# A change to a kernel

A Trainium2 kernel in raw Bass. Each change is traced through the code before it is run; then its result is given, and at the end why.

## The inputs

From the reference program:

~~~python
kernel_name = 'mk_xattn_ffn_d2_seqx_r8_f35d84'
~~~

The reference program's inputs, by name, type and shape:

~~~text
x: float32 [32, 128, 128]
ctx_1024: float32 [32, 77, 128]
L0_xattn_Wq: float32 [128, 128]
L0_xattn_bq: float32 [128]
L0_xattn_Wk: float32 [128, 128]
L0_xattn_bk: float32 [128]
L0_xattn_Wv: float32 [128, 128]
L0_xattn_bv: float32 [128]
L0_xattn_Wo: float32 [128, 128]
L0_xattn_bo: float32 [128]
L0_ffn_Wg: float32 [128, 16]
L0_ffn_w1: float32 [16, 128, 512]
L0_ffn_w2: float32 [16, 512, 128]
L1_ffn_W_up: float32 [512, 128]
L1_ffn_W_down: float32 [128, 512]
L1_ffn_W_q: float32 [512, 128]
L1_ffn_keys: float32 [4, 64, 2, 64]
L1_ffn_down_embed: float32 [512, 128]
L1_ffn_up_embed: float32 [512, 128]
~~~

## The kernel

This version passes the check below. Parts that the changes do not touch are left out, as marked.

~~~python
from contextlib import ExitStack
import numpy as np
import concourse.bass as bass
from concourse import mybir
F32 = mybir.dt.float32
BF16 = mybir.dt.bfloat16
U32 = mybir.dt.uint32
ALU = mybir.AluOpType
ACT = mybir.ActivationFunctionType
AXX = mybir.AxisListType.X
P = 128
D = 128
NT = 32
BT = 4
NB = NT // BT
NI = NB // 2
TK = 77
HEADS_A = 16
DH = D // HEADS_A
KJ = TK // HEADS_A
KA = KJ * HEADS_A
NE = 16
CAP = NT * P // NE
F = 512
FC = F // P
NBUF = 4
HP = 4
NK = 64
TOP = 8
PE_N = 512
XI = PE_N // NK
LATE = 4
SUMS = TOP + (TOP - 1) * LATE
DENSE = XI * NK
WIDE = DENSE + SUMS
HD = 1
EPS = 1e-5
MASKED = -1e30
DUMP = NT * P
class Steps:
    def __init__(self, eng, sem):
        self.eng, self.sem, self.n = eng, sem, 0
    def turn(self):
        self.eng.sem_clear(self.sem)
        self.n = 0
    def mark(self, ins):
        ins.then_inc(self.sem, 1)
        self.n += 1
        return self.n
    def need(self, n):
        self.eng.wait_ge(self.sem, n)
    def __call__(self, ins):
        self.need(self.mark(ins))
def program(nc, a):
    with ExitStack() as ctx:
        def sb(name, shape, dt=F32):
            return ctx.enter_context(nc.sbuf_tensor(f"{name}_sb", shape, dt))
        def sem(name):
            return ctx.enter_context(nc.semaphore(name))
        bank = [ctx.enter_context(nc.psum_tensor(f"bank{n}", [P, 512], F32)) for n in range(8)]
        two = range(2)
# ... lines 62 to 66 left out
        before = sb("before", [P, P], BF16)
# ... lines 68 to 152 left out
        tail = [sb(f"tail{p}", [P, 1]) for p in two]
        w_t = [sb(f"w_t{p}", [P, FC, P]) for p in two]
        wts_a, wts_d, wts_z, ctx_in = sem("wts_a"), sem("wts_d"), sem("wts_z"), sem("ctx_in")
        held = sem("held")
        consts, pool_steps, dve_steps = sem("consts"), sem("pool_steps"), sem("dve_steps")
# ... lines 158 to 160 left out
        (stat_ready, rstd_ready, xn_ready, xnt_mm, xnt_ready, kv_mm, km_ready, vm_ready, g_mm, g_ready, u_mm, u_ready,
         sc_mm, shift_ready, exp_ready, attn_ready, at_mm, at_ready, o_mm, x1_ready, xh_ready, xht_mm, xht_ready,
         lg_mm, lshift_ready, lexp_ready, oh_ready, carry_ready, loc_mm, loc_read, rows_ready) = map(sem, (
            "stat_ready rstd_ready xn_ready xnt_mm xnt_ready kv_mm km_ready vm_ready g_mm g_ready u_mm u_ready "
            "sc_mm shift_ready exp_ready attn_ready at_mm at_ready o_mm x1_ready xh_ready xht_mm xht_ready "
            "lg_mm lshift_ready lexp_ready oh_ready carry_ready loc_mm loc_read rows_ready").split())
        xh_free = sem("xh_free")
        scattered = [sem(f"scattered{p}") for p in two]
        w_in = [sem(f"w_in{b}") for b in range(NBUF)]
        xe_in = [sem(f"xe_in{b}") for b in range(NBUF)]
        xet_mm, xet_ready, h_mm, h_lo, h_hi, y_mm, y_ready = map(sem, "xet_mm xet_ready h_mm h_lo h_hi y_mm y_ready".split())
        y_out = [sem(f"y_out{p}") for p in two]
        made_row_ready = sem("made_row_ready")
        gathered = [sem(f"gathered{p}") for p in two]
        (x2_ready, cstat_ready, crstd_ready, cxn_ready, cxnt_mm, cxnt_ready, csc_mm, cmax_ready, cexp_ready, cpt_mm,
         cpt_ready, co_mm, x3_ready) = map(sem, (
            "x2_ready cstat_ready crstd_ready cxn_ready cxnt_mm cxnt_ready csc_mm cmax_ready cexp_ready cpt_mm "
            "cpt_ready co_mm x3_ready").split())
        (down_mm, xt3_mm, xt3_ready, cxh_ready, sim_mm, sim_ready, score_mm, score_ready, up_mm, h1_ready, near_ready, vv_ready,
         best_ready, bexp_ready, pp_ready, masked_ready, weigh_dve, weigh_pool, silu_ready, tail_ready, wt_mm, wt_ready,
         out_mm, x4_ready) = map(sem, (
            "down_mm xt3_mm xt3_ready cxh_ready sim_mm sim_ready score_mm score_ready up_mm h1_ready near_ready vv_ready "
            "best_ready bexp_ready pp_ready masked_ready weigh_dve weigh_pool silu_ready tail_ready wt_mm wt_ready "
            "out_mm x4_ready").split())
        xt_in = [sem(f"xt_in{p}") for p in two]
        stored = [sem(f"stored{p}") for p in two]
        block = ctx.enter_context(nc.Block())
        def load_expert(eng, e, b):
            eng.dma_start(w1[b][:, :], a["w1"][bass.ds(e, 1), :, :].rearrange("o m f -> m (o f)")).then_inc(w_in[b], 16)
            eng.dma_start(w2[b][:, :, :], a["w2"][bass.ds(e, 1), :, :].rearrange("o (c f) m -> f (o c) m", c=FC)
                          ).then_inc(w_in[b], 16)
        x_rows = a["x"].rearrange("b t d -> t b d")
        out_rows = a["out"].rearrange("b t d -> t b d")
        def begin(eng, sems, by=1):
            for s in sems:
                eng.sem_inc(s, by)
        def hold(eng, s, value):
            eng.wait_ge(s, value)
            eng.sem_inc(held, 1)
        @block.sync
        def _(sp):
            begin(sp, (*x_in, *xe_in, *y_out, *xt_in), 16)
            for t, name in ((wk_t, "wk_t"), (wv_t, "wv_t"), (wq, "wq"), (wo_t, "wo_t")):
                sp.dma_start(t[:, :], a[name]).then_inc(wts_a, 16)
            with sp.Fori(0, NI) as i:
                for p in two:
                    sp.wait_ge(x_in[p], 16 + 32 * i)
                    sp.dma_start(x_all[:, bass.ds(i * 2 * BT + p * BT, BT), :],
                                 x_rows[:, bass.ds(i * 2 * BT + p * BT, BT), :]).then_inc(x_in[p], 16)
                    sp.dma_start(ctx_t[:, bass.ds(i * 2 * BT + p * BT, BT), :],
                                 a["ctx_t"][:, bass.ds(i * 2 * BT + p * BT, BT), :]).then_inc(x_in[p], 16)
            for p in two:
                sp.wait_ge(scattered[p], 16 * BT * NI)
            def experts(i, more):
                for b in range(NBUF):
                    sp.wait_ge(xe_in[b], 16 + 16 * i)
                    sp.wait_ge(xet_mm, 1 + NBUF * i)
                    sp.dma_start(xe[b][:, :, :],
                                 a["slots"][bass.ds(i * NBUF * CAP + b * CAP, CAP), :].rearrange("(s p) d -> p s d", p=P)
                                 ).then_inc(xe_in[b], 16)
                for b in range(NBUF):
                    sp.wait_ge(y_ready, 1 + NBUF * i + b + 1)
                    sp.dma_start(a["made"][bass.ds(i * NBUF * CAP + b * CAP, CAP), :].rearrange("(s p) d -> p s d", p=P),
                                 ye[b % 2][:, :, :]).then_inc(y_out[b % 2], 16)
                    if more:
                        load_expert(sp, i * NBUF + NBUF + b, b)
            with sp.Fori(0, NE // NBUF - 1) as i:
                experts(i, True)
            experts(NE // NBUF - 1, False)
            def load_d(i):
                for p in two:
                    sp.wait_ge(up_mm, 1 + 2 * i)
                    sp.wait_ge(xt_in[p], 16 + 16 * i)
                    sp.dma_start(xt[p][:, :], x3_t[:, bass.ds(i * 2 + p, 1), :].rearrange("d o t -> d (o t)")
                                 ).then_inc(xt_in[p], 16)
            def store_d(i):
                for p in two:
                    sp.wait_ge(x4_ready, 1 + 2 * i + p + 1)
                    sp.dma_start(out_rows[:, bass.ds(i * 2 + p, 1), :],
                                 x_all[:, bass.ds(i * 2 + p, 1), :]).then_inc(stored[p], 16)
            sp.wait_ge(xt3_ready, 1 + NB)
            load_d(0)
            load_d(1)
            with sp.Fori(2, NT // 2) as i:
                load_d(i)
                store_d(i - 2)
            store_d(NT // 2 - 2)
            store_d(NT // 2 - 1)
            for p in two:
                sp.wait_ge(stored[p], 16 * (NT // 2))
        @block.gpsimd
        def _(pool):
            begin(pool, (xh_free,))
            step = Steps(pool, pool_steps)
            step(pool.memset(ident[:, :], 0.0))
# ... lines 256 to 277 left out
            step(pool.iota(iota_e[:, :], [[1, NE]], 0, 0, True))
            step(pool.iota(dump_row[:, :], [[P, NT]], DUMP, 1, True))
            step(pool.memset(carry[:, :], 0.0))
            pool.nop().then_inc(consts, 1)
            pool.wait_ge(zeroed, 64)
            def root(ready, dst, src, done):
                pool.wait_ge(*ready)
                pool.tensor_tensor(dst, src, minus_half[:, 0:BT], ALU.pow).then_inc(done, 1)
            with pool.Fori(0, NI) as i:
# ... lines 287 to 290 left out
                for p in two:
                    hold(pool, rows_ready, 2 * i + p + 1)
                    for t in range(BT):
                        pool.indirect_dma_start(out=a["slots"], out_offset=bass.IndirectOffsetOnAxis(
                            ap=scatter_row[p][:, t:t + 1], axis=0), in_=xh[p][:, t, :], in_offset=None
                        ).then_inc(scattered[p], 16)
                for p in two:
# ... lines 298 to 301 left out
            def gathers(i):
                for p in two:
                    pool.wait_ge(x2_ready, 1 + 2 * i)
                    pool.tensor_copy(made_row[p][:, :], gather_row[:, bass.ds(i * 2 * BT + p * BT, BT)]).then_inc(made_row_ready, 1)
                    hold(pool, made_row_ready, 2 * i + p + 1)
                    for t in range(BT):
                        pool.indirect_dma_start(out=yg[p][:, t, :], out_offset=None, in_=a["made"],
                                                in_offset=bass.IndirectOffsetOnAxis(
                            ap=made_row[p][:, t:t + 1], axis=0)
                        ).then_inc(gathered[p], 16)
            def roots_c(i, after):
                for q in two:
                    root((cstat_ready, 4 * i + after + q + 1),
                         rstd[q][:, :],
                         (ve3 if after else ve)[q][:, :], crstd_ready)
# ... lines 317 to 323 left out
            def sums(i):
                for p in two:
                    pool.wait_ge(near_ready, 2 * i + p + 1)
                    pool.tensor_tensor(vv[p][:, :, 0:DENSE].rearrange("p h (i j) -> p h i j", i=XI),
                                       near[p][:, :, 2 * TOP:3 * TOP].unsqueeze(3).broadcast_to([P, HP, XI, NK]),
                                       sim_y[p][:, :, :].unsqueeze(2).broadcast_to([P, HP, XI, NK]),
                                       ALU.add).then_inc(vv_ready, 1)
            def weigh_p(j):
                for p in two:
                    pool.wait_ge(score_ready, 1 + 2 * j + p + 1)
                    pool.wait_ge(masked_ready, 2 * j + p + 1)
                    pool.tensor_tensor(pp[p][:, HD:HP, :], pp[p][:, HD:HP, :],
                                       score[p][:, :].unsqueeze(1).broadcast_to([P, HP - HD, WIDE]),
                                       ALU.mult).then_inc(weigh_pool, 1)
            sums(0)
            with pool.Fori(1, NT // 2) as i:
                weigh_p(i - 1)
                sums(i)
            weigh_p(NT // 2 - 1)
        @block.scalar
        def _(act):
            begin(act, (xht_ready, at_ready, xet_ready, cpt_ready, wt_ready, score_ready, h1_ready, xt3_ready))
            for t, src in ((bq[:, :], a["bq"].rearrange("(e o) -> e o", o=1)), (bk[:, :], a["bk"].rearrange("(e o) -> e o", o=1)),
                           (bv[:, :], a["bv"].rearrange("(e o) -> e o", o=1)), (wg[:, :], a["wg"]),
                           (bo_rows[:, :], a["bo"].rearrange("(o e) -> o e", o=1).broadcast_to([KA, D]))):
                act.dma_start(t, src).then_inc(wts_a, 16)
            act.dma_start(wq1[:, :, :], a["w_q"].rearrange("(c q) d -> q c d", q=P)).then_inc(wts_z, 16)
            act.dma_start(keys1[:, :, :], a["keys"]).then_inc(wts_z, 16)
            for b in range(NBUF):
                load_expert(act, b, b)
            act.dma_start(ctx_nat[:, :, :], a["ctx"].rearrange("b k d -> k b d")).then_inc(ctx_in, 16)
            for t, src in ((w_up_t[:, :], a["w_up_t"]), (w_down_t[:, :, :], a["w_down_t"].rearrange("(c i) d -> i c d", c=FC)),
                           (down_t[:, :], a["down_t"]), (up_e[:, :, :], a["up_e"].rearrange("(c i) d -> i c d", c=FC))):
                act.dma_start(t, src).then_inc(wts_d, 16)
            def copy(done, dst, src):
                act.activation(dst, src, ACT.Copy).then_inc(done, 1)
            with act.Fori(0, NI) as i:
                def each(ready, work, k=1):
                    for p in two:
                        act.wait_ge(ready, 2 * i + p + 1)
                        work(p)
                each(xnt_mm, lambda p: copy(xnt_ready, xn_t[p][:, :, :], bank[4 * p + 2][:, :].rearrange("p (b t) -> p b t", b=BT)))
                def g_out(p):
                    act.activation(gk[p][:, :, :], bank[4 * p + 1][:, 0:BT * KA].rearrange("p (b k) -> p b k", b=BT), ACT.Copy)
                    copy(g_ready, ck[p][:, :, :], bank[4 * p + 1][0:1, BT * KA:2 * BT * KA].rearrange("p (b k) -> p b k", b=BT))
                each(g_mm, g_out)
                each(shift_ready, lambda p: act.activation(attn[p][:, :, :], attn[p][:, :, :], ACT.Exp, scale=DH ** -0.5
                                                           ).then_inc(exp_ready, 1))
                each(at_mm, lambda p: copy(at_ready, attn_t[p][:, :, :], bank[4 * p + 3][0:KA, :].rearrange("p (b t) -> p b t", b=BT)))
                each(xht_mm, lambda p: copy(xht_ready, xn_t[p][:, :, :], bank[4 * p + 2][:, :].rearrange("p (b t) -> p b t", b=BT)))
                each(lshift_ready, lambda p: act.activation(lexp[p][:, :, :], lexp[p][:, :, :], ACT.Exp).then_inc(lexp_ready, 1))
            with act.Fori(0, NE // NBUF) as i:
                def slots_out(b):
                    act.wait_ge(h_mm, 1 + NBUF * i + max(b - 1, 0))
                    act.wait_ge(xet_mm, 1 + NBUF * i + b + 1)
                    copy(xet_ready, xe_t[b % 2][:, :], bank[b % 2][:, 0:CAP])
                def relu_lo(b):
                    act.wait_ge(y_mm, 1 + NBUF * i + max(b - 1, 0))
                    act.wait_ge(h_mm, 1 + NBUF * i + b + 1)
                    act.activation(he[b % 2][:, 0:2, :], bank[2 + 2 * (b % 2)][:, :].rearrange("p (c s) -> p c s", c=2),
                                   ACT.Relu).then_inc(h_lo, 1)
# ... lines 385 to 390 left out
            with act.Fori(0, NI) as i:
                def each(ready, work):
                    for p in two:
                        act.wait_ge(ready, 2 * i + p + 1)
                        work(p)
                each(cxnt_mm, lambda p: copy(cxnt_ready, xn_t[p][:, :, :], bank[4 * p][:, :].rearrange("p (b t) -> p b t", b=BT)))
                def exps(p):
                    for t in range(BT):
                        ins = act.activation(sc[p][:, t, :], sc[p][:, t, :], ACT.Exp, bias=cmax[p][:, t:t + 1],
                                             accum_out=csum[p][:, t:t + 1])
                    ins.then_inc(cexp_ready, 1)
                each(cmax_ready, exps)
                each(cpt_mm, lambda p: copy(cpt_ready, p_t[p][:, :, :], bank[4 * p + 2][0:TK, :].rearrange("p (b t) -> p b t", b=BT)))
                each(xt3_mm, lambda p: copy(xt3_ready, x3_t[:, bass.ds(i * 2 * BT + p * BT, BT), :],
                                            bank[4 * p][:, :].rearrange("p (b t) -> p b t", b=BT)))
            def front(i):
                for p in two:
                    act.wait_ge(sim_mm, 2 * i + p + 1)
                    both = bank[4 * p + 1][:, :].rearrange("p (s h k) -> p s h k", s=2, h=HP)
                    act.activation(sim_x[p][:, :, 2 * TOP:], both[:, 0], ACT.Copy)
                    copy(sim_ready, sim_y[p][:, :, :], both[:, 1])
                for p in two:
                    act.wait_ge(up_mm, 1 + 2 * i + p + 1)
                    act.wait_ge(down_mm, 1 + 2 * i)
                    act.activation(h1[p][:, :, :], bank[4 * p][:, :].rearrange("p (c t) -> p c t", c=FC), ACT.Silu
                                   ).then_inc(h1_ready, 1)
            def silus(j, p):
                act.wait_ge(weigh_dve, 2 * j + p + 1)
                act.activation(pp[p][:, 0:HD, :], pp[p][:, 0:HD, :], ACT.Silu)
                act.wait_ge(weigh_pool, 2 * j + p + 1)
                for h in range(HD, HP):
                    ins = act.activation(pp[p][:, h, :], pp[p][:, h, :], ACT.Silu, scale=bsum[p][:, h:h + 1])
                ins.then_inc(silu_ready, 1)
            def score_out(i, p):
                act.wait_ge(score_mm, 2 * i + p + 1)
                act.activation(score[p][:, 0:PE_N], bank[4 * p + 2][:, :], ACT.Copy)
                copy(score_ready, score[p][:, PE_N:WIDE], bank[4 * p + 2][:, PE_N - 1:PE_N].broadcast_to([P, SUMS]))
            def weights_out(j, p):
                act.wait_ge(wt_mm, 2 * j + p + 1)
                copy(wt_ready, w_t[p][:, :, :], bank[4 * p + 1][:, :].rearrange("p (c t) -> p c t", c=FC))
            def exps(i, p):
                act.wait_ge(best_ready, 2 * i + p + 1)
                act.activation(bexp[p][:, :, :], best[p][:, :, :], ACT.Exp).then_inc(bexp_ready, 1)
                act.wait_ge(vv_ready, 2 * i + p + 1)
                act.activation(pp[p][:, :, :], vv[p][:, :, :], ACT.Exp).then_inc(pp_ready, 1)
            def turn(i, j):
                if i is not None:
                    front(i)
                for p in two:
                    if j is not None:
                        silus(j, p)
                    if i is not None:
                        score_out(i, p)
                for p in two:
                    if j is not None:
                        weights_out(j, p)
                    if i is not None:
                        exps(i, p)
            turn(0, None)
            with act.Fori(1, NT // 2) as i:
                turn(i, i - 1)
            turn(None, NT // 2 - 1)
        @block.tensor
        def _(pe):
            begin(pe, (xet_mm, h_mm, y_mm, up_mm, down_mm))
            pe.wait_ge(consts, 1)
            pe.wait_ge(wts_z, 32)
            for s in two:
                for h in range(HP):
                    c, lo = s * 2 + h // 2, (h % 2) * NK
                    ins = pe.matmul(bank[6 + h % 2][:, c * NK:(c + 1) * NK], wq1[lo:lo + NK, c, :],
                                    keys1[lo:lo + NK, c, :], start=True, stop=True, skip_group_check=True)
                    ins.then_inc(z_mm, 1)
            pe.wait_ge(z_ready, 2)
            pe.wait_ge(wts_a, 16 * 9)
            pe.wait_ge(consts, 2)
            with pe.Fori(0, NI) as i:
                def turn(p):
                    return 2 * i + p + 1
                for p in two:
                    pe.wait_ge(x_in[p], 16 + 32 * i + 32)
                    pe.wait_ge(loc_read, 1 + 2 * i)
                    kv = bank[4 * p][:, :].rearrange("p (v b k) -> p v b k", v=2, b=BT)
                    pe.matmul(kv[:, 0], wk_t[:, :], ctx_t[:, bass.ds(i * 2 * BT + p * BT, BT), 0:KA], start=True, stop=True)
                    pe.matmul(kv[:, 1], wv_t[:, :], ctx_t[:, bass.ds(i * 2 * BT + p * BT, BT), 0:KA], start=True, stop=True).then_inc(kv_mm, 1)
                for p in two:
                    pe.wait_ge(xn_ready, turn(p))
                    pe.wait_ge(xht_ready, 1 + 2 * i)
                    for t in range(BT):
                        ins = pe.transpose(bank[4 * p + 2][:, t * P:(t + 1) * P], xn[p][:, t, :], ident[:, :])
                    ins.then_inc(xnt_mm, 1)
                for p in two:
                    pe.wait_ge(km_ready, turn(p))
                    pe.wait_ge(x1_ready, 1 + 2 * i)
                    kf = km[p][:, :, :].rearrange("p b k -> p (b k)")
                    pe.matmul(bank[4 * p + 1][:, 0:BT * KA], wq[:, :], kf, start=True, stop=True)
                    pe.matmul(bank[4 * p + 1][0:1, BT * KA:2 * BT * KA], bq[:, :], kf, start=True, stop=True).then_inc(g_mm, 1)
                for p in two:
                    pe.wait_ge(vm_ready, turn(p))
                    pe.wait_ge(at_ready, 1 + 2 * i)
                    for t in range(BT):
                        ins = pe.matmul(bank[4 * p + 3][0:KA, t * D:(t + 1) * D], vm[p][:, t, :], wo_t[:, :], start=True, stop=True)
# ... lines 493 to 508 left out
                for p in two:
                    pe.wait_ge(at_ready, 1 + turn(p))
                    for t in range(BT):
                        ins = pe.matmul(bank[4 * p + 1][:, t * D:(t + 1) * D], attn_t[p][:, t, :], uv[p][:, t, :], start=True, stop=True)
# ... lines 513 to 518 left out
                for p in two:
                    pe.wait_ge(xht_ready, 1 + turn(p))
                    for t in range(BT):
                        ins = pe.matmul(bank[4 * p][:, t * NE:(t + 1) * NE], xn_t[p][:, t, :], wg[:, :], start=True, stop=True)
                    ins.then_inc(lg_mm, 1)
                for p in two:
# ... lines 525 to 527 left out
                    for t in range(BT - 1):
                        left = BT - 1 - t
                        pe.matmul(o[:, (t + 1) * NE:].rearrange("p (b e) -> p b e", b=left), ones_bf[:, :],
                                  onehot[p][:, t:t + 1, :].broadcast_to([P, left, NE]), start=False, stop=False)
                    pe.wait_ge(carry_ready, 1 + 2 * i + p)
                    pe.matmul(o.rearrange("p (b e) -> p b e", b=BT), ones_bf[:, :],
                              carry[:, :].unsqueeze(1).broadcast_to([P, BT, NE]), start=False, stop=True).then_inc(loc_mm, 1)
            pe.wait_ge(loc_read, 1 + NB)
            with pe.Fori(0, NE // NBUF) as i:
                def slots_t(b):
                    pe.wait_ge(xe_in[b], 16 + 16 * i + 16)
                    pe.wait_ge(xet_ready, 1 + NBUF * i + max(b - 1, 0))
                    for s in two:
                        ins = pe.transpose(bank[b % 2][:, s * P:(s + 1) * P], xe[b][:, s, :], ident[:, :])
                    ins.then_inc(xet_mm, 1)
                def hidden(b):
                    pe.wait_ge(w_in[b], 32 * i + 32)
                    pe.wait_ge(xet_ready, 1 + NBUF * i + b + 1)
                    for c in range(FC):
                        ins = pe.matmul(bank[2 + 2 * (b % 2) + c // 2][:, (c % 2) * CAP:(c % 2 + 1) * CAP],
                                        w1[b][:, c * P:(c + 1) * P], xe_t[b % 2][:, :], start=True, stop=True)
                    ins.then_inc(h_mm, 1)
                def make(b):
                    pe.wait_ge(h_lo, NBUF * i + b + 1)
                    pe.wait_ge(h_hi, NBUF * i + b + 1)
                    pe.wait_ge(y_ready, 1 + NBUF * i + max(b - 1, 0))
                    for s in two:
                        for c in range(FC):
                            ins = pe.matmul(bank[6 + b % 2][:, s * D:(s + 1) * D], he[b % 2][:, c, s * P:(s + 1) * P],
                                            w2[b][:, c, :], start=c == 0, stop=c == FC - 1)
                    ins.then_inc(y_mm, 1)
                slots_t(0)
                slots_t(1)
                hidden(0)
                hidden(1)
                for b in range(2, NBUF):
                    slots_t(b)
                    make(b - 2)
                    hidden(b)
                make(NBUF - 2)
                make(NBUF - 1)
            pe.wait_ge(y_ready, 1 + NE)
            pe.wait_ge(ctx_in, 16)
            with pe.Fori(0, NI) as i:
                def turn(p):
                    return 2 * i + p + 1
                for p in two:
                    pe.wait_ge(cxn_ready, turn(p))
                    pe.wait_ge(xt3_ready, 1 + 2 * i)
                    for t in range(BT):
                        ins = pe.transpose(bank[4 * p][:, t * P:(t + 1) * P], xn[p][:, t, :], ident[:, :])
# ... lines 579 to 589 left out
                        ins = pe.transpose(bank[4 * p + 2][0:TK, t * P:(t + 1) * P], sc[p][:, t, :], ident[:, :])
                    ins.then_inc(cpt_mm, 1)
                for p in two:
                    pe.wait_ge(cpt_ready, 1 + turn(p))
                    pe.wait_ge(x3_ready, 1 + 2 * i)
                    for t in range(BT):
                        ins = pe.matmul(bank[4 * p + 3][:, t * D:(t + 1) * D], p_t[p][:, t, :],
                                        ctx_nat[:, bass.ds(i * 2 * BT + p * BT + t, 1), :].rearrange("k o d -> k (o d)"),
                                        start=True, stop=True)
                    ins.then_inc(co_mm, 1)
                for p in two:
                    pe.wait_ge(cxh_ready, turn(p))
                    for t in range(BT):
                        ins = pe.transpose(bank[4 * p][:, t * P:(t + 1) * P], xh[p][:, t, :], ident[:, :])
                    ins.then_inc(xt3_mm, 1)
            pe.wait_ge(xt3_ready, 1 + NB)
            pe.wait_ge(x3_ready, 1 + NB)
            pe.wait_ge(wts_d, 64)
            def front(i):
                for p in two:
                    pe.wait_ge(xt_in[p], 32 + 16 * i)
                    pe.wait_ge(wt_ready, 1 + 2 * i - 2 * (i is not FIRST))
                    pe.matmul(bank[4 * p + 1][:, :], xt[p][:, :], z1[:, :], start=True, stop=True).then_inc(sim_mm, 1)
                for p in two:
                    pe.wait_ge(score_ready, 1 + 2 * i)
                    pe.matmul(bank[4 * p + 2][:, :], xt[p][:, :], down_t[:, :], start=True, stop=True).then_inc(score_mm, 1)
                for p in two:
                    pe.wait_ge(h1_ready, 1 + 2 * i)
                    for c in range(FC):
                        ins = pe.matmul(bank[4 * p][:, c * P:(c + 1) * P], w_up_t[:, c * P:(c + 1) * P], xt[p][:, :],
                                        start=True, stop=True)
                    ins.then_inc(up_mm, 1)
            def down(j):
                for p in two:
                    pe.wait_ge(h1_ready, 1 + 2 * j + p + 1)
                    pe.wait_ge(x4_ready, 1 + 2 * j)
                    for c in range(FC):
                        ins = pe.matmul(bank[4 * p + 3][:, 0:D], h1[p][:, c, :], w_down_t[:, c, :], start=c == 0, stop=False)
                    ins.then_inc(down_mm, 1)
            def back(i, j):
                for p in two:
                    if i is not None:
                        pe.wait_ge(sim_ready, 2 * i + p + 1)
                    pe.wait_ge(tail_ready, 2 * j + p + 1)
                    for c in range(FC):
                        for h in range(HP):
                            ins = pe.matmul(bank[4 * p + 1][:, c * P:(c + 1) * P], pp[p][:, h, c * P:(c + 1) * P], ident[:, :],
                                            is_transpose=True, start=h == 0, stop=h == HP - 1)
                    ins.then_inc(wt_mm, 1)
                for p in two:
                    pe.wait_ge(wt_ready, 1 + 2 * j + p + 1)
                    for c in range(FC):
                        ins = pe.matmul(bank[4 * p + 3][:, 0:D], w_t[p][:, c, :], up_e[:, c, :], start=False, stop=c == FC - 1)
                    ins.then_inc(out_mm, 1)
            FIRST = 0
            front(FIRST)
            with pe.Fori(1, NT // 2) as i:
                down(i - 1)
                front(i)
                back(i, i - 1)
            down(NT // 2 - 1)
            back(None, NT // 2 - 1)
        @block.vector
        def _(dve):
            begin(dve, (loc_read, x1_ready, carry_ready, y_ready, x3_ready, x4_ready, x2_ready))
            step = Steps(dve, dve_steps)
            def blk(i, p):
                return bass.ds(i * 2 * BT + p * BT, BT)
            def tile(i, p, t):
                return bass.ds(i * 2 * BT + p * BT + t, 1)
            def x_tile(i, p, t):
                return x_all[:, tile(i, p, t), :].rearrange("p o d -> p (o d)")
            def statistics(i, p, done, ve):
                for t in range(BT):
                    ins = dve.bn_stats(bn[p][:, t, :], x_tile(i, p, t))
                step(ins)
                for t in range(BT):
                    ins = dve.bn_aggr(mv[p][:, t, :], bn[p][:, t, :])
                step(ins)
                dve.tensor_scalar(ve[p][:, :], mv[p][:, :, 1], EPS, None, ALU.add).then_inc(done, 1)
            def normalise(i, p, dst, done):
                for t in range(BT):
                    ins = dve.tensor_scalar(dst[:, t, :], x_tile(i, p, t), mv[p][:, t, 0:1], rstd[p][:, t:t + 1],
                                            ALU.subtract, ALU.mult)
                ins.then_inc(done, 1)
# ... lines 675 to 680 left out
            with dve.Fori(0, NI) as i:
                step.turn()
                def turn(p):
                    return 2 * i + p + 1
# ... lines 685 to 717 left out
                for p in two:
                    dve.wait_ge(o_mm, turn(p))
                    dve.tensor_tensor(x_all[:, blk(i, p), :], x_all[:, blk(i, p), :],
                                      bank[4 * p + 1][:, :].rearrange("p (b d) -> p b d", b=BT), ALU.add).then_inc(x1_ready, 1)
                    hold(dve, x1_ready, 1 + turn(p))
                    statistics(i, p, stat_ready, ve)
                for p in two:
# ... lines 725 to 741 left out
                for p in two:
                    dve.wait_ge(oh_ready, turn(p))
                    dve.wait_ge(loc_mm, turn(p))
                    step(dve.tensor_reduce(ohsum[:, :], onehot[p][:, :, :].rearrange("p b e -> p e b"), AXX, ALU.add))
                    dve.tensor_tensor(carry[:, :], carry[:, :], ohsum[:, :], ALU.add).then_inc(carry_ready, 1)
                    dve.wait_ge(carry_ready, 1 + turn(p))
                    dve.tensor_tensor(place[p][:, :, :], onehot[p][:, :, :],
                                      bank[4 * p][:, 256:256 + BT * NE].rearrange("p (b e) -> p b e", b=BT),
                                      ALU.mult).then_inc(loc_read, 1)
                    dve.wait_ge(loc_read, 1 + turn(p))
                    step(dve.tensor_reduce(loc[p][:, :], place[p][:, :, :], AXX, ALU.add))
                    step(dve.tensor_scalar(valid[p][:, :], loc[p][:, :], float(CAP), None, ALU.is_lt))
                    step(dve.tensor_scalar(loc[p][:, :], loc[p][:, :], float(CAP - 1), None, ALU.min))
                    step(dve.scalar_tensor_tensor(out=slot[p][:, :], in0=eidx[p][:, :], scalar=float(CAP), in1=loc[p][:, :],
                                                  op0=ALU.mult, op1=ALU.add))
# ... lines 757 to 765 left out
            with dve.Fori(0, NE // NBUF) as i:
                def relu_hi(b):
                    dve.wait_ge(y_mm, 1 + NBUF * i + max(b - 1, 0))
                    dve.wait_ge(h_mm, 1 + NBUF * i + b + 1)
                    dve.tensor_scalar(he[b % 2][:, 2:4, :], bank[3 + 2 * (b % 2)][:, :].rearrange("p (c s) -> p c s", c=2),
                                      0.0, None, ALU.max).then_inc(h_hi, 1)
                def rows_out(b):
                    dve.wait_ge(y_mm, 1 + NBUF * i + b + 1)
                    dve.wait_ge(y_out[b % 2], 16 + 32 * i + 16 * (b // 2))
                    dve.tensor_copy(ye[b % 2][:, :, :], bank[6 + b % 2][:, 0:CAP].rearrange("p (s d) -> p s d", s=2)
                                    ).then_inc(y_ready, 1)
                relu_hi(0)
                relu_hi(1)
# ... lines 779 to 783 left out
            with dve.Fori(0, NI) as i:
                step.turn()
                def turn(p):
                    return 2 * i + p + 1
                for p in two:
                    dve.wait_ge(gathered[p], 16 * BT * i + 16 * BT)
                    for t in range(BT):
                        ins = dve.scalar_tensor_tensor(out=x_tile(i, p, t), in0=yg[p][:, t, :], scalar=gate[:, tile(i, p, t)],
                                                       in1=x_tile(i, p, t), op0=ALU.mult, op1=ALU.add)
                    ins.then_inc(x2_ready, 1)
                    hold(dve, x2_ready, 1 + turn(p))
                    statistics(i, p, cstat_ready, ve)
                for p in two:
# ... lines 797 to 806 left out
                    dve.wait_ge(cexp_ready, turn(p))
                    step(dve.reciprocal(csum[p][:, :], csum[p][:, :]))
                for p in two:
                    dve.wait_ge(co_mm, turn(p))
                    for t in range(BT):
                        ins = dve.scalar_tensor_tensor(out=x_tile(i, p, t), in0=bank[4 * p + 3][:, t * D:(t + 1) * D],
                                                       scalar=csum[p][:, t:t + 1], in1=x_tile(i, p, t), op0=ALU.mult, op1=ALU.add)
                    ins.then_inc(x3_ready, 1)
                    hold(dve, x3_ready, 1 + turn(p))
                    statistics(i, p, cstat_ready, ve3)
                for p in two:
                    dve.wait_ge(crstd_ready, 4 * i + 2 + p + 1)
                    normalise(i, p, xh[p], cxh_ready)
            def masks(j):
                for p in two:
                    dve.wait_ge(bexp_ready, 2 * j + p + 1)
                    step(dve.tensor_reduce(bsum[p][:, :], bexp[p][:, :, :], AXX, ALU.add))
                    summed = step.mark(dve.reciprocal(bsum[p][:, :], bsum[p][:, :]))
                for p in two:
                    dve.wait_ge(pp_ready, 2 * j + p + 1)
                    for h in range(HP):
                        ins = dve.scalar_tensor_tensor(out=pp[p][:, h, :], in0=vv[p][:, h, :], scalar=best[p][:, h, TOP - 1:TOP],
                                                       in1=pp[p][:, h, :], op0=ALU.is_ge, op1=ALU.mult)
                    ins.then_inc(masked_ready, 1)
                step.need(summed)
                for p in two:
                    dve.wait_ge(masked_ready, 2 * j + p + 1)
                    dve.wait_ge(score_ready, 1 + 2 * j + p + 1)
                    for h in range(HD):
                        ins = dve.scalar_tensor_tensor(out=pp[p][:, h, :], in0=pp[p][:, h, :], scalar=bsum[p][:, h:h + 1],
                                                       in1=score[p][:, :], op0=ALU.mult, op1=ALU.mult)
                    ins.then_inc(weigh_dve, 1)
            def tails(j, p):
                dve.wait_ge(silu_ready, 2 * j + p + 1)
                step(dve.tensor_reduce(tail[p][:, :], pp[p][:, :, DENSE:WIDE], mybir.AxisListType.XY, ALU.add))
                dve.tensor_tensor(pp[p][:, 0, PE_N - 1:PE_N], pp[p][:, 0, PE_N - 1:PE_N], tail[p][:, :], ALU.add
                                  ).then_inc(tail_ready, 1)
            def tops(i, p):
                hold(dve, sim_ready, 2 * i + p + 1)
                for h in range(HP):
                    ins = dve.max(sim_x[p][:, h, TOP:2 * TOP], sim_x[p][:, h, 2 * TOP + XI:])
                others = step.mark(ins)
                for h in range(HP):
                    ins = dve.max(top_y[p][:, h, :], sim_y[p][:, h, :])
                step.need(others)
                for h in range(HP):
                    ins = dve.max(sim_x[p][:, h, 0:TOP], sim_x[p][:, h, TOP:2 * TOP + XI])
                step(ins)
                step(dve.tensor_tensor(most[p][:, :], sim_x[p][:, :, 0], top_y[p][:, :, 0], ALU.add))
                near_n = dve.tensor_tensor(near[p][:, :, :], sim_x[p][:, :, 0:3 * TOP],
                                           most[p][:, :].unsqueeze(2).broadcast_to([P, HP, 3 * TOP]), ALU.subtract)
                near_n.then_inc(near_ready, 1)
                dve.wait_ge(near_ready, 2 * i + p + 1)
                for dst, at in ((pair[p][:, :, :], 0), (vv[p][:, :, DENSE:WIDE], TOP)):
                    dve.tensor_tensor(dst[:, :, 0:TOP], near[p][:, :, at:at + 1].broadcast_to([P, HP, TOP]), top_y[p][:, :, :], ALU.add)
                    ins = dve.tensor_tensor(dst[:, :, TOP:SUMS].rearrange("p h (r c) -> p h r c", c=LATE),
                                            near[p][:, :, at + 1:at + TOP].unsqueeze(3).broadcast_to([P, HP, TOP - 1, LATE]),
                                            top_y[p][:, :, 0:LATE].unsqueeze(2).broadcast_to([P, HP, TOP - 1, LATE]), ALU.add)
                step(ins)
                for h in range(HP):
                    ins = dve.max(best[p][:, h, :], pair[p][:, h, :])
                ins.then_inc(best_ready, 1)
            def turn(i, j):
                step.turn()
                if j is not None:
                    masks(j)
                for p in two:
                    if i is not None:
                        tops(i, p)
                    if j is not None:
                        tails(j, p)
                if j is not None:
                    for p in two:
                        dve.wait_ge(out_mm, 2 * j + p + 1)
                        xs = x_all[:, bass.ds(2 * j + p, 1), :].rearrange("p o d -> p (o d)")
                        dve.tensor_tensor(xs, xs, bank[4 * p + 3][:, 0:D], ALU.add).then_inc(x4_ready, 1)
            turn(0, None)
            with dve.Fori(1, NT // 2) as i:
                turn(i, i - 1)
            turn(None, NT // 2 - 1)
def kernel(**inputs):
    from concourse import bacc
    from concourse.bass_utils import run_bass_kernel_spmd
    i = {name: np.asarray(value) for name, value in inputs.items()}
    keys = i["L1_ffn_keys"].transpose(2, 0, 3, 1)
    keys = keys.reshape(2, HP // 2, 2 * NK, NK).reshape(HP, P, NK).transpose(1, 0, 2)
    arrays = {
        "x": i["x"], "ctx": i["ctx_1024"], "ctx_t": i["ctx_1024"].transpose(2, 0, 1),
        "wq": i["L0_xattn_Wq"], "wk_t": i["L0_xattn_Wk"].T, "wv_t": i["L0_xattn_Wv"].T, "wo_t": i["L0_xattn_Wo"].T,
        "bq": i["L0_xattn_bq"], "bk": i["L0_xattn_bk"], "bv": i["L0_xattn_bv"], "bo": i["L0_xattn_bo"],
        "wg": i["L0_ffn_Wg"], "w1": i["L0_ffn_w1"], "w2": i["L0_ffn_w2"],
        "w_up_t": i["L1_ffn_W_up"].T, "w_down_t": i["L1_ffn_W_down"].T, "w_q": i["L1_ffn_W_q"], "keys": keys,
# ... lines 899 to 902 left out
    args = {name: nc.dram_tensor(name, value.shape, F32, kind="ExternalInput").ap() for name, value in arrays.items()}
    args["out"] = nc.dram_tensor("out", (NT, P, D), F32, kind="ExternalOutput").ap()
    args["slots"] = nc.dram_tensor("slots", (DUMP + NT * P, D), F32, kind="Internal").ap()
    args["made"] = nc.dram_tensor("made", (NE * CAP, D), F32, kind="Internal").ap()
# ... lines 907 to 909 left out
~~~

## The check

Each version is built for the chip and then run in the instruction-level simulator with its race detector on. The run must end, and the outputs must be finite and agree with the reference within bounds. A version can fail by a data race, a semaphore race, a deadlock, NaN or inf, wrong values, a read of memory that it has not written, or a refusal by the build. The simulator fills memory that was never written with NaN and refuses most reads of bytes that still belong to an earlier tile.

## Change 1, to the kernel above

~~~diff
--- before.py
+++ after.py
@@ -342,7 +342,7 @@
             weigh_p(NT // 2 - 1)
         @block.scalar
         def _(act):
-            begin(act, (xht_ready, at_ready, xet_ready, cpt_ready, wt_ready, score_ready, h1_ready, xt3_ready))
+            begin(act, (xht_ready, at_ready, xet_ready, cpt_ready, score_ready, h1_ready, xt3_ready))
             for t, src in ((bq[:, :], a["bq"].rearrange("(e o) -> e o", o=1)), (bk[:, :], a["bk"].rearrange("(e o) -> e o", o=1)),
                            (bv[:, :], a["bv"].rearrange("(e o) -> e o", o=1)), (wg[:, :], a["wg"]),
                            (bo_rows[:, :], a["bo"].rearrange("(o e) -> o e", o=1).broadcast_to([KA, D]))):
@@ -409,6 +409,7 @@
                     both = bank[4 * p + 1][:, :].rearrange("p (s h k) -> p s h k", s=2, h=HP)
                     act.activation(sim_x[p][:, :, 2 * TOP:], both[:, 0], ACT.Copy)
                     copy(sim_ready, sim_y[p][:, :, :], both[:, 1])
+            def hidden(i):
                 for p in two:
                     act.wait_ge(up_mm, 1 + 2 * i + p + 1)
                     act.wait_ge(down_mm, 1 + 2 * i)
@@ -425,9 +426,6 @@
                 act.wait_ge(score_mm, 2 * i + p + 1)
                 act.activation(score[p][:, 0:PE_N], bank[4 * p + 2][:, :], ACT.Copy)
                 copy(score_ready, score[p][:, PE_N:WIDE], bank[4 * p + 2][:, PE_N - 1:PE_N].broadcast_to([P, SUMS]))
-            def weights_out(j, p):
-                act.wait_ge(wt_mm, 2 * j + p + 1)
-                copy(wt_ready, w_t[p][:, :, :], bank[4 * p + 1][:, :].rearrange("p (c t) -> p c t", c=FC))
             def exps(i, p):
                 act.wait_ge(best_ready, 2 * i + p + 1)
                 act.activation(bexp[p][:, :, :], best[p][:, :, :], ACT.Exp).then_inc(bexp_ready, 1)
@@ -441,10 +439,11 @@
                         silus(j, p)
                     if i is not None:
                         score_out(i, p)
-                for p in two:
-                    if j is not None:
-                        weights_out(j, p)
-                    if i is not None:
+                if i is not None:
+                    hidden(i)
+                    for p in two:
+                        if j is not None:
+                            act.wait_ge(wt_mm, 2 * j + p + 1)
                         exps(i, p)
             turn(0, None)
             with act.Fori(1, NT // 2) as i:
@@ -605,14 +604,17 @@
             pe.wait_ge(xt3_ready, 1 + NB)
             pe.wait_ge(x3_ready, 1 + NB)
             pe.wait_ge(wts_d, 64)
-            def front(i):
+            def keys_and_scores(i):
                 for p in two:
                     pe.wait_ge(xt_in[p], 32 + 16 * i)
-                    pe.wait_ge(wt_ready, 1 + 2 * i - 2 * (i is not FIRST))
+                    if i is not FIRST:
+                        pe.wait_ge(sim_ready, 2 * i)
+                        pe.wait_ge(wt_ready, 2 * i - 1)
                     pe.matmul(bank[4 * p + 1][:, :], xt[p][:, :], z1[:, :], start=True, stop=True).then_inc(sim_mm, 1)
                 for p in two:
                     pe.wait_ge(score_ready, 1 + 2 * i)
                     pe.matmul(bank[4 * p + 2][:, :], xt[p][:, :], down_t[:, :], start=True, stop=True).then_inc(score_mm, 1)
+            def up(i):
                 for p in two:
                     pe.wait_ge(h1_ready, 1 + 2 * i)
                     for c in range(FC):
@@ -626,10 +628,8 @@
                     for c in range(FC):
                         ins = pe.matmul(bank[4 * p + 3][:, 0:D], h1[p][:, c, :], w_down_t[:, c, :], start=c == 0, stop=False)
                     ins.then_inc(down_mm, 1)
-            def back(i, j):
-                for p in two:
-                    if i is not None:
-                        pe.wait_ge(sim_ready, 2 * i + p + 1)
+            def back(j):
+                for p in two:
                     pe.wait_ge(tail_ready, 2 * j + p + 1)
                     for c in range(FC):
                         for h in range(HP):
@@ -642,16 +642,18 @@
                         ins = pe.matmul(bank[4 * p + 3][:, 0:D], w_t[p][:, c, :], up_e[:, c, :], start=False, stop=c == FC - 1)
                     ins.then_inc(out_mm, 1)
             FIRST = 0
-            front(FIRST)
+            keys_and_scores(FIRST)
+            up(FIRST)
             with pe.Fori(1, NT // 2) as i:
+                keys_and_scores(i)
                 down(i - 1)
-                front(i)
-                back(i, i - 1)
+                up(i)
+                back(i - 1)
             down(NT // 2 - 1)
-            back(None, NT // 2 - 1)
+            back(NT // 2 - 1)
         @block.vector
         def _(dve):
-            begin(dve, (loc_read, x1_ready, carry_ready, y_ready, x3_ready, x4_ready, x2_ready))
+            begin(dve, (wt_ready, loc_read, x1_ready, carry_ready, y_ready, x3_ready, x4_ready, x2_ready))
             step = Steps(dve, dve_steps)
             def blk(i, p):
                 return bass.ds(i * 2 * BT + p * BT, BT)
@@ -822,14 +824,12 @@
                     dve.wait_ge(bexp_ready, 2 * j + p + 1)
                     step(dve.tensor_reduce(bsum[p][:, :], bexp[p][:, :, :], AXX, ALU.add))
                     summed = step.mark(dve.reciprocal(bsum[p][:, :], bsum[p][:, :]))
-                for p in two:
                     dve.wait_ge(pp_ready, 2 * j + p + 1)
                     for h in range(HP):
                         ins = dve.scalar_tensor_tensor(out=pp[p][:, h, :], in0=vv[p][:, h, :], scalar=best[p][:, h, TOP - 1:TOP],
                                                        in1=pp[p][:, h, :], op0=ALU.is_ge, op1=ALU.mult)
                     ins.then_inc(masked_ready, 1)
-                step.need(summed)
-                for p in two:
+                    step.need(summed)
                     dve.wait_ge(masked_ready, 2 * j + p + 1)
                     dve.wait_ge(score_ready, 1 + 2 * j + p + 1)
                     for h in range(HD):
@@ -841,6 +841,9 @@
                 step(dve.tensor_reduce(tail[p][:, :], pp[p][:, :, DENSE:WIDE], mybir.AxisListType.XY, ALU.add))
                 dve.tensor_tensor(pp[p][:, 0, PE_N - 1:PE_N], pp[p][:, 0, PE_N - 1:PE_N], tail[p][:, :], ALU.add
                                   ).then_inc(tail_ready, 1)
+            def weights_out(j, p):
+                dve.wait_ge(wt_mm, 2 * j + p + 1)
+                dve.tensor_copy(w_t[p][:, :, :], bank[4 * p + 1][:, :].rearrange("p (c t) -> p c t", c=FC)).then_inc(wt_ready, 1)
             def tops(i, p):
                 hold(dve, sim_ready, 2 * i + p + 1)
                 for h in range(HP):
@@ -876,6 +879,8 @@
                     if j is not None:
                         tails(j, p)
                 if j is not None:
+                    for p in two:
+                        weights_out(j, p)
                     for p in two:
                         dve.wait_ge(out_mm, 2 * j + p + 1)
                         xs = x_all[:, bass.ds(2 * j + p, 1), :].rearrange("p o d -> p (o d)")
~~~

### Trace

1. The diff, hunk by hunk.
 - The initial increment of `wt_ready` leaves ACT's `begin`.
 - ACT `front` is split: the SiLU part becomes `hidden(i)`, touching `h1`, banks 0/4, `up_mm`, `down_mm`.
 - ACT `weights_out` is removed (`w_t`, banks 1/5, `wt_mm`, `wt_ready`).
 - ACT `turn`: `hidden(i)` follows the scores, and a bare `wt_mm` wait stands before `exps`.
 - PE `front` is split into `keys_and_scores` and `up`. The sim matmul waits on `sim_ready` 2i and `wt_ready` 2i-1.
 - PE `back(j)` loses its `sim_ready` wait.
 - PE loop order becomes keys, down, up, back.
 - DVE `begin` gains `wt_ready`.
 - DVE `masks` merges its loops, so `summed` is per p.
 - DVE gains `weights_out`, called after the tails.

2. Initial counts. `wt_ready` gets 1 from DVE's `begin`, then 1 per `dve.tensor_copy(w_t[p]...)`. All its increments now come from one engine. After j it stands at 1+2(j+1).
 - PE in `back(j)` waits `1 + 2 * j + p + 1`: for j=0, 2 and 3; for j=30 (the last), 62 and 63. These match the copies.
 - In `keys_and_scores(i)` the wait is 2i-1. At i=1 it is 1, met by `begin`; at i=7 it is 13, the state after j=5; at i=31 it is 61, after j=29. Earlier in its own stream PE has already waited for that in `back(i-2)`.

3. Banks 1 and 5, trip by trip. For i: sim matmul, ACT `front(i)` reads, transposes of `back(i-1)`, DVE `weights_out(i-1)` reads, sim of i+1.
 - Sim(i) over the transposes' data: `wt_ready` 2i-1 says j=i-2 was copied out.
 - Sim(i) against ACT's read of sim(i-1): `sim_ready` 2i. That semaphore has no initial increment, and 2i is both halves through i-1.
 - Trip 0 skips both waits. The old wait there was for 1, already given, and the phase boundary `pe.wait_ge(x3_ready, 1 + NB)` still stands before it.

4. Can the transposes of `back(j)` overwrite sim(i) before ACT has read it, now that the `sim_ready` wait is gone? The remaining wait is `tail_ready` 2j+p+1. DVE produces it in `tails(j, p)`, which `turn` issues after `tops(i, p)`, and that begins with `hold(dve, sim_ready, 2 * i + p + 1)`. With i=1, p=0: DVE passes 3 on `sim_ready` before `tail_ready` can reach 1. With p=1: 4 before 2. The increment comes from ACT's second copy, and the Trainium skill gives ScalarE's queue as strict FIFO, so the first copy's read of the bank precedes it. In the last turn i is None and no sim exists. The order is carried through DVE.

5. `w_t[p]` moves to DVE. Its previous reader is the PE matmul of j-1 that ends in `out_mm`. DVE waits `out_mm` 2(j-1)+p+1 for both p at the end of its prior turn, before `weights_out(j, 0)`. The copy's source is written before `wt_mm` 2j+p+1. The operands are F32 PSUM [128, 4, 128] to F32 SBUF of the same shape, one PSUM input, which VectorE may read. The following `tensor_tensor` uses bank 3/7 and `x_all`, disjoint from the copy. The first read of `w_t` on PE waits for this copy's `wt_ready`.

6. Does ACT still protect `pp`? `exps(i, p)` overwrites `pp[p]`, last read by the transposes of j. The removed copy carried a `wt_mm` wait; `act.wait_ge(wt_mm, 2 * j + p + 1)` replaces it directly ahead of `exps`. Turn 0 has no transposes of an earlier j before it. `bexp` is protected by `weigh_dve`, waited for in `silus(j, p)` earlier in the turn.

7. ACT's `front(i)` may now run earlier, since the PE sim precedes `down`. It overwrites `sim_x` and `sim_y`, read by DVE `tops(i-1)` and Pool `sums(i-1)`. ACT's prior turn ended in `exps(i-1, p)`, which waits `best_ready` (after all of `tops`) and `vv_ready` (Pool's read of `sim_y`). For both p those waits precede `front(i)`.

8. `xt[p]`: SP's `load_d(i)` waits `up_mm` 1+2i, both halves of `up(i-1)`. The skill says MATMULs complete in program order, and sim and score of i-1 are issued before `up(i-1)`, so all readers are done. PE's `xt_in` wait is 32+16i, the count after load i.
 Score bank 2/6: `score_ready` 1+2i means both halves of i-1 were read out. SBUF `score[p]` is rewritten after `silus(j, p)` waited for both weighing engines.

9. `h1` and bank 0/4. `up(i)` waits `h1_ready` 1+2i, so ACT has read the bank for i-1. `hidden(i)` waits `down_mm` 1+2i, so both down products of i-1 have read `h1`. Bank 3/7: `down(j)` opens accumulation after `x4_ready` 1+2j. Only that bank's own group continues it; keys, up and transposes use other banks, so no `first_mm` falls within its zero region.

10. `masks(j)` merged. Per p the step counts run 1 (reduce, waited), 2 (reciprocal), need 2; then 3, 4, need 4. In the first half `summed` is 2, which this half's reciprocal meets. `bsum[p]` is therefore complete before `weigh_dve` of that p, and ACT's `scale=bsum[p]` read follows that. `step.turn()` clears only after the last `tails` step was waited for, since every mark has its need.

11. Is there a cycle? Trip i=1, j=0:
 - PE `keys_and_scores(1)` needs load 1 (`up(0)`), `sim_ready` 2 and `score_ready` 3; the last two come from ACT turn 0, which reaches `score_out(0)` with no j work.
 - PE `down(0)` needs `h1_ready` 2 and 3: ACT's `hidden(0)` in turn 0 needs `up_mm` 2, 3 and `down_mm` 1, all available. `up(1)` needs `h1_ready` 3.
 - DVE `masks(0)` needs `exps(0, p)`, which needs `tops(0, p)` and Pool `sums(0)`; none wants PE trip 1.
 - ACT turn 1: sim, `silus(0)`, scores, then `hidden(1)` needs `down(0)` and `up(1)`. PE never waits on `hidden(1)` in this trip.
 - PE `back(0)` needs the tails, so `silu_ready` 1 and 2; ACT issues those before `hidden(1)`. DVE `tops(1)` needs only `front(1)`.
 - ACT's `wt_mm` waits 1 and 2 need the transposes, not `exps(1)`. DVE's `weights_out` frees PE's `wt_ready`, then `out_mm`, then x4.
 A middle trip shifts these by one: `down(6)` at i=7 needs `x4_ready` 13, finished in DVE turn 6. The SP chain holds too: `load_d(i)` follows `store_d(i-3)`, which needs x4 of i-3 from PE trip i-2. The last turn, j=31 alone, runs `down(31)`, `back(31)`, `silus`, `tails`, `weights_out(31)` and x4, with nothing pending on an i.

12. Names: `FIRST` is set before its first call; the loop value is not that object, so the two extra waits are traced only in the loop. `hidden` and `back` are each called with one argument in their own engine's scope. Omitted lines concern earlier phases and declarations; none decides a step above.

13. Weighing: no fault was found. The riskiest new access is the transpose into bank 1/5 without a direct `sim_ready` wait, closed by `hold(dve, sim_ready, 2 * i + p + 1)` ahead of `tails`. Next is DVE's write of `w_t`, closed by the preceding turn's `out_mm` wait. The forecast is that the version passes.

Verdict before the run: it passes the check (chance of passing: 94 in 100).

### Result

The version passed the check.

## Why change 1 passed

A near version failed with a data race:

~~~text
RaceCondition: Single-core race (core 0)
WRITE(arena_sb) without proper synchronization with prior op READ(arena_sb) which is DVE instruction #899, but this WRITE is only synchronized with DVE instructions through #898.
Prior Instruction I-2259 : DVE TensorReduce wait:S[silu_ready]>=R[DVE_tmp_2193] out=[dt.float32@tail0_sb_set:[[1, 128], [1, 1]]] in=[dt.float32@arena_sb_set+4896:[[8768, 128], [548, 4], [1, 36]]] op=AluOpType.add axis=AxisListType.XY  update:S[dve_steps]++1
[cut]
~~~

From that version to this one:

~~~diff
--- before.py
+++ after.py
@@ -443,4 +443,6 @@
                     hidden(i)
                     for p in two:
+                        if j is not None:
+                            act.wait_ge(wt_mm, 2 * j + p + 1)
                         exps(i, p)
             turn(0, None)
~~~

The easiest place to break was ACT's `exps(i, p)`, which overwrites all of `pp[p]`. DVE issues `tops(i, p)` before `tails(j, p)`, and `best_ready` comes from `tops`. That wait therefore says nothing about the tail reduction that still reads `pp[p][:, :, DENSE:WIDE]`. The waits in `hidden(i)`, on `up_mm` and `down_mm`, do not reach that reduction either.

The line that keeps it right is `act.wait_ge(wt_mm, 2 * j + p + 1)`. PE raises `wt_mm` after transposes that waited for `tail_ready`, and DVE raises `tail_ready` after the waited-for reduction and the add into column `PE_N - 1`. One wait thus covers DVE's tail accesses and PE's reads of `pp[p]`. Before the change, that wait stood in ACT's `weights_out`.

The near version lacks exactly this wait. Its message names a DVE TensorReduce that waits on `silu_ready` and writes `tail0_sb`, with an input of 4 rows of 36 at pitch 548: SUMS is 36 and WIDE is 548, so this is `tails(j, 0)`. The write is ordered only through DVE #898 while the read is #899. The writer is not printed; likely it is the `ACT.Exp` into `pp[0]`, with #898 the last `dve.max` that raises `best_ready`.

The deciding rule comes from the code and the message: a semaphore raised before a read does not order a write after it.

On a chip. No chip run of this version is shown, and a pass in the simulator leaves that open.

The trace in hindsight. The forecast was right. Step 6 decided it: it pairs the removed copy's `wt_mm` wait with the new bare one, though it names only the transposes and not DVE's tail reduction, which the near run hit.

Steps 2 and 11 miscount the loop. "for j=30 (the last), 62 and 63" is false: NT // 2 is 16, so the last j is 15, with waits of 32 and 33. "at i=31 it is 61, after j=29" is false: the last i is 15, with a wait of 29, after j=13. "The last turn, j=31 alone" is j=15. The arguments hold with the right numbers.

Steps 3 and 12 partly rest on left-out lines, for the earlier users of the banks and the declarations. The pass settles the build and the absence of a cycle in the simulator.

To carry over. When a copy is moved off an engine, check what its wait also protected for that engine's later writes, and whether the remaining semaphores are raised before or after the last read on each other engine.
